# A change to a kernel

A Trainium2 kernel in raw Bass. Each change is traced through the code before it is run; then its result is given, and at the end why.

## The kernel

This version passes the check below. Parts that the changes do not touch are left out, as marked.

~~~python
from contextlib import ExitStack
import numpy as np
import concourse.bass as bass
from concourse import mybir
F32 = mybir.dt.float32
F32R = mybir.dt.float32r
BF16 = mybir.dt.bfloat16
I32 = mybir.dt.int32
ALU = mybir.AluOpType
ACT = mybir.ActivationFunctionType
AX = mybir.AxisListType
P = 128
TOK = 1024
DIM = 512
NT = TOK // P
# ... lines 16 to 21 stand in the diff
        self.x_tok = self.sb("x_tok", [P, NT, DIM], F32)
        self.x_feat = self.sb("x_feat", [P, KC, TOK], F32)
        self.ident = self.sb("ident", [P, P], F32)
        self.stats = self.sb("ln_stats", [P, NT, 6], F32)
        self.mean_var = self.sb("ln_mean_var", [P, NT, 2], F32)
# ... lines 27 to 32 stand in the diff
    def sb(self, name, shape, dt, ctx=None):
        return (ctx or self.ctx).enter_context(self.nc.sbuf_tensor(name, shape, dt))
    def sem(self, name):
        return self.ctx.enter_context(self.nc.semaphore(name))
class Tail:
    NAMES = ("out_ready", "out_taken", "ln_step", "var_ready", "std_ready", "normed", "transposed", "feat_ready")
    def __init__(self, chip, out_bank, tr_bank, last=False):
        self.c, self.out_bank, self.tr_bank, self.last = chip, out_bank, tr_bank, last
        (self.out_ready, self.out_taken, self.ln_step, self.var_ready, self.std_ready, self.normed,
         self.transposed, self.feat_ready) = chip.tail_sems
        self.base = NT * chip.tails
        chip.tails += 1
    def dve(self, dve, t, bias=None):
        c, nc = self.c, self.c.nc
        row = c.x_tok[:, t, :]
        def step(ins):
            c.ln_count += 1
            ins.then_inc(self.ln_step, 1)
            dve.wait_ge(self.ln_step, c.ln_count)
        dve.wait_ge(self.out_ready, self.base + t + 1)
        if bias is None:
            nc.vector.tensor_tensor(row, row, self.out_bank[t % 2][:, :], ALU.add).then_inc(self.out_taken, 1)
            dve.wait_ge(self.out_taken, self.base + t + 1)
        else:
            nc.vector.tensor_tensor(row, row, self.out_bank[t % 2][:, :], ALU.add).then_inc(self.out_taken, 1)
            dve.wait_ge(self.out_taken, self.base + t + 1)
            step(nc.vector.tensor_tensor(row, row, bias[:, :], ALU.add))
        step(nc.vector.bn_stats(c.stats[:, t, :], row))
        nc.vector.bn_aggr(c.mean_var[:, t, :], c.stats[:, t, :]).then_inc(self.var_ready, 1)
        dve.wait_ge(self.std_ready, self.base + t + 1)
        step(nc.vector.reciprocal(c.rstd[:, t:t + 1], c.std[:, t:t + 1]))
        nc.vector.tensor_scalar(row, row, c.mean_var[:, t, 0:1], c.rstd[:, t:t + 1],
                                ALU.subtract, ALU.mult).then_inc(self.normed, 1)
    def act_std(self, act, t):
        c, nc = self.c, self.c.nc
        act.wait_ge(self.var_ready, self.base + t + 1)
        nc.scalar.activation(c.std[:, t:t + 1], c.mean_var[:, t, 1:2], ACT.Sqrt,
                             bias=c.eps[:, 0:1]).then_inc(self.std_ready, 1)
    def act_copy(self, act, t):
        c, nc = self.c, self.c.nc
        act.wait_ge(self.transposed, self.base + t + 1)
        src = self.tr_bank[t % 2][:, :].rearrange("p (k n) -> p k n", k=KC)
        nc.scalar.copy(c.x_feat[:, :, t * P:(t + 1) * P], src).then_inc(self.feat_ready, 1)
    def act(self, act):
        for t in range(NT):
            self.act_std(act, t)
            if t and not self.last:
                self.act_copy(act, t - 1)
        if not self.last:
            self.act_copy(act, NT - 1)
            act.wait_ge(self.feat_ready, self.base + NT)
    def pe(self, pe, t):
        c, nc = self.c, self.c.nc
        if self.last:
            return
        pe.wait_ge(self.normed, self.base + t + 1)
        if t >= 2:
            pe.wait_ge(self.feat_ready, self.base + t - 1)
        for k in range(KC):
            ins = nc.tensor.transpose(self.tr_bank[t % 2][:, k * P:(k + 1) * P],
                                      c.x_tok[:, t, k * P:(k + 1) * P], c.ident[:, :])
        ins.then_inc(self.transposed, 1)
def each_tile(eng, tiles, body):
    body(0, 0, True)
    body(1, 1, True)
    if tiles >= 4:
        with eng.Fori(1, tiles // 2) as i:
            body(2 * i, 0, False)
            body(2 * i + 1, 1, False)
    if tiles % 2:
        body(tiles - 1, 0, False)
def setup(c, x_tok_dram, x_feat_dram):
    nc = c.nc
    c.eps = c.sb("eps", [P, 1], F32)
    loaded, ready, zeroed = c.sem("x_loaded"), c.sem("const_ready"), c.sem("ident_zeroed")
    with nc.Block() as block:
        @block.sync
        def _(sp):
            sp.dma_start(c.x_feat[:, :, :], x_feat_dram.rearrange("(k p) n -> p k n", p=P)).then_inc(loaded, 16)
            sp.dma_start(c.x_tok[:, :, :], x_tok_dram.rearrange("(t p) n -> p t n", p=P)).then_inc(loaded, 16)
            sp.wait_ge(loaded, 32)
        @block.gpsimd
        def _(pool):
            nc.gpsimd.memset(c.eps[:, :], EPS)
            nc.gpsimd.memset(c.ident[:, :], 0.0).then_inc(zeroed, 1)
            pool.wait_ge(zeroed, 1)
# ... lines 119 to 152 stand in the diff
                if scale is not None:
# ... lines 154 to 276 stand in the diff
    tiles = a["L0_w"].shape[0]
# ... lines 278 to 286 stand in the diff
        proj_loaded, small_loaded = c.sem("series_proj_loaded"), c.sem("series_small_loaded")
        fuse_loaded, projected = c.sem("series_fuse_loaded"), c.sem("series_projected")
# ... lines 289 to 295 stand in the diff
            sp.dma_start(w_fuse[:, :, :], a["L0_fuse"]).then_inc(fuse_loaded, 16)
        def project(pe):
            pe.wait_ge(proj_loaded, 16)
            for which in range(2):
                for half in range(2):
                    for k in range(KC):
                        ins = nc.tensor.matmul(c.bank[4 + 2 * which + half][:, :], w_proj[:, which, k, :],
                                               c.x_feat[:, k, half * HALF:(half + 1) * HALF],
                                               start=k == 0, stop=k == KC - 1)
            ins.then_inc(projected, 1)
        def series(pe, t, bank):
            if t == 0:
                pe.wait_ge(fuse_loaded, 16)
                pe.wait_ge(step, G + 5)
            for m in range(G + 1):
# ... lines 311 to 317 stand in the diff
            count = 0
            def then(ins):
                nonlocal count
                count += 1
                ins.then_inc(step, 1)
                dve.wait_ge(step, count)
# ... lines 324 to 330 stand in the diff
                nc.vector.tensor_copy(terms[:, 0, cols], c.bank[4 + half][:, :])
                then(nc.vector.tensor_scalar(delta[:, cols], c.bank[6 + half][:, :], point[:, 0:1], None,
                                             ALU.subtract))
            then(nc.vector.tensor_scalar(keep[:, :], delta[:, :], THD, None, ALU.is_le))
            then(nc.vector.scalar_tensor_tensor(keep[:, :], delta[:, :], -THD, keep[:, :], ALU.is_ge, ALU.mult))
            dve.wait_ge(ratio_ready, 1)
            for m in range(1, G + 1):
                then(nc.vector.scalar_tensor_tensor(terms[:, m, :], terms[:, m - 1, :], ratio[:, m - 1:m],
                                                    delta[:, :], ALU.mult, ALU.mult))
# ... lines 340 to 346 stand in the diff
        pe.wait_ge(tail.out_taken, tail.base + t - 1)
    for k in range(chunks):
        ins = nc.tensor.matmul(tail.out_bank[t % 2][:, :], c.x_feat[:, k, t * P:(t + 1) * P], w[:, k, :],
                               start=k == 0, stop=k == chunks - 1)
    ins.then_inc(tail.out_ready, 1)
def merged_lora(c, a):
    nc = c.nc
    E, R, K = 8, 64, P
    RC = E * R // P
    with ExitStack() as own:
        def sb(n, shape):
            return c.sb(f"lora_{n}", shape, F32, own)
        def sem(n):
            return c.sem(f"lora_{n}")
# ... lines 361 to 367 left out
        tail = Tail(c, c.bank[4:6], c.bank[6:8])
# ... lines 369 to 372 left out
        with nc.Block() as block:
# ... lines 374 to 414 left out
            def _(dve):
# ... lines 416 to 422 left out
                nc.vector.tensor_scalar(mean[:, :], mean[:, :], 1.0 / TOK, None, ALU.mult).then_inc(mean_ready, 1)
# ... lines 424 to 435 left out
                for r in range(RC):
                    for h in range(P // R):
                        rows, expert = slice(h * R, (h + 1) * R), r * (P // R) + h
# ... lines 439 to 447 left out
def single_key_attention(c, a):
    nc = c.nc
    KV, PER = 8, 4
    with ExitStack() as own:
        def sb(n, shape):
            return c.sb(f"single_{n}", shape, F32, own)
        def sem(n):
            return c.sem(f"single_{n}")
        wv, wo = sb("wv", [P, KV, DIM]), sb("wo", [P, KV, PER, DIM])
        pair, wo_sum, w_eff = sb("pair", [P, 2, DIM]), sb("wo_sum", [P, KV, DIM]), sb("w_eff", [P, KC, DIM])
        tail = Tail(c, c.bank[4:6], c.bank[6:8])
        wv_loaded, wo_loaded = sem("wv_loaded"), [sem(f"wo_loaded{g}") for g in range(KV)]
        paired, summed, merged, eff_ready = sem("paired"), sem("summed"), sem("merged"), sem("eff_ready")
# ... lines 461 to 469 stand in the diff
                for g in range(KV):
                    pe.wait_ge(summed, g + 1)
                    for i in range(KC):
                        ins = nc.tensor.matmul(c.bank[i][:, :], wv[:, g, i * P:(i + 1) * P], wo_sum[:, g, :],
# ... lines 474 to 476 left out
                for t in range(NT):
                    product_tiles(c, pe, tail, w_eff, t)
                    if t:
                        tail.pe(pe, t - 1)
# ... lines 481 to 489 stand in the diff
                        dve.wait_ge(summed, g)
                    nc.vector.tensor_tensor(pair[:, :, :], wo[:, g, 0:2, :], wo[:, g, 2:4, :], ALU.add)\
                        .then_inc(paired, 1)
                    dve.wait_ge(paired, g + 1)
# ... lines 494 to 496 left out
                for i in range(KC):
                    ins = nc.vector.tensor_copy(w_eff[:, i, :], c.bank[i][:, :])
                ins.then_inc(eff_ready, 1)
                for t in range(NT):
                    tail.dve(dve, t)
def two_loras(c, a):
    nc = c.nc
    R, SCALING = 64, 16 / 64
    with ExitStack() as own:
        def sb(n, shape):
            return c.sb(f"two_{n}", shape, F32, own)
        def sem(n):
            return c.sem(f"two_{n}")
        base, w_eff, bias = sb("base", [P, KC, DIM]), sb("w_eff", [P, KC, DIM]), sb("bias", [P, DIM])
        low, high = sb("low", [R, 2, DIM]), sb("high", [R, 2, DIM])
        low_sum, high_sum = sb("low_sum", [R, DIM]), sb("high_sum", [R, DIM])
        tail = Tail(c, c.bank[4:6], c.bank[6:8])
        loaded, summed, delta_ready, eff_ready = sem("loaded"), sem("summed"), sem("delta"), sem("eff")
        base_loaded = sem("base_loaded")
        with nc.Block() as block:
            @block.sync
            def _(sp):
                sp.dma_start(low[:, :, :], a["L2_low"]).then_inc(loaded, 16)
                sp.dma_start(high[:, :, :], a["L2_high"]).then_inc(loaded, 16)
                sp.dma_start(base[:, :, :], a["L2_base"]).then_inc(base_loaded, 16)
                sp.dma_start(bias[:, :], a["L2_bias"].partition_broadcast(P)).then_inc(base_loaded, 16)
# ... lines 523 to 538 left out
            def _(dve):
                dve.wait_ge(loaded, 32)
# ... lines 541 to 549 left out
C_DIM, C_DEPTH, C_FF = 64, 4, 256
class Rotation:
    LEVELS = 10
    def __init__(self, c, own):
# ... lines 554 to 564 left out
        self.loaded, self.step = c.sem("rot_loaded"), c.sem("rot_step")
# ... lines 566 to 568 left out
    def load(self, sp, a):
        sp.dma_start(self.par[:, :, :], a["L2_par"]).then_inc(self.loaded, 16)
    def act(self, act):
        nc, small = self.c.nc, self.small
        act.wait_ge(self.size_ready, 1)
        nc.scalar.activation(small[:, 5, :], small[:, 4, :], ACT.Sqrt).then_inc(self.root_ready, 1)
        act.wait_ge(self.size_ready, 2)
        nc.scalar.activation(self.decay[:, :], small[:, 6, :], ACT.Tanh).then_inc(self.decay_ready, 1)
    def dve(self, dve):
        nc, small, par = self.c.nc, self.small, self.par
        count = 0
        def then(ins):
            nonlocal count
            count += 1
            ins.then_inc(self.turn_step, 1)
            dve.wait_ge(self.turn_step, count)
        tt, ts, stt = nc.vector.tensor_tensor, nc.vector.tensor_scalar, nc.vector.scalar_tensor_tensor
        big, zero, re, im, size, root, length = (small[:, i, :] for i in range(7))
        dve.wait_ge(self.loaded, 16)
        then(stt(re, par[:, 0, :], -1.0, par[:, 0, :], ALU.mult, ALU.max))
        then(stt(im, par[:, 1, :], -1.0, par[:, 1, :], ALU.mult, ALU.max))
        then(tt(big, re, im, ALU.max))
        then(ts(zero, big, 0.0, None, ALU.is_equal))
        then(tt(length, big, zero, ALU.add))
        then(nc.vector.reciprocal(size, length))
        then(tt(re, par[:, 0, :], size, ALU.mult))
        then(tt(im, par[:, 1, :], size, ALU.mult))
        then(tt(re, re, zero, ALU.add))
        then(tt(size, re, re, ALU.mult))
        then(tt(root, im, im, ALU.mult))
        tt(size, size, root, ALU.add).then_inc(self.size_ready, 1)
        dve.wait_ge(self.root_ready, 1)
        then(tt(length, big, root, ALU.mult))
        nc.vector.tensor_copy(length, length).then_inc(self.size_ready, 1)
        then(nc.vector.reciprocal(size, root))
        then(tt(re, re, size, ALU.mult))
        then(tt(im, im, size, ALU.mult))
        then(tt(size, re, re, ALU.mult))
        then(tt(root, im, im, ALU.mult))
        then(tt(size, size, root, ALU.add))
        then(ts(size, size, -0.5, 1.5, ALU.mult, ALU.add))
        turn = self.turn
        then(tt(turn[:, 0, 0, :], re, size, ALU.mult))
        then(tt(turn[:, 0, 1, :], im, size, ALU.mult))
        for n in range(1, self.LEVELS):
            cos, sin = turn[:, n - 1, 0, :], turn[:, n - 1, 1, :]
            then(tt(re, cos, cos, ALU.mult))
            then(tt(im, sin, sin, ALU.mult))
            then(tt(turn[:, n, 0, :], re, im, ALU.subtract))
            then(stt(turn[:, n, 1, :], cos, 2.0, sin, ALU.mult, ALU.mult))
        nc.vector.tensor_copy(re, re).then_inc(self.turns_ready, 1)
    def pool(self, pool):
# ... lines 621 to 628 left out
        for half, (re, im, sign) in enumerate(((1.0, 0.0, 1.0), (0.0, 1.0, -1.0))):
            rows = slice(half * C_DIM, (half + 1) * C_DIM)
# ... lines 631 to 634 left out
        for level in range(self.LEVELS):
            n = 1 << level
            cos, sin = (self.turn[:, level, i, :].unsqueeze(2).to_broadcast([P, C_DEPTH, n]) for i in range(2))
            src, dst = slice(0, n), slice(n, 2 * n)
# ... lines 639 to 645 left out
        pool.wait_ge(self.loaded, 16)
# ... lines 647 to 651 left out
def conv_stack(c, a):
    nc, rot = c.nc, c.rot
    FT = C_FF // P
    LOW = C_DIM
    with ExitStack() as own:
        def sb(n, shape):
            return c.sb(f"conv_{n}", shape, F32, own)
        def sem(n):
            return c.sem(f"conv_{n}")
# ... lines 661 to 663 left out
        cols, col, last_cols = sb("cols", [P, C_DEPTH, 4 + FT]), sb("col", [P, 4 + FT]), sb("last_cols", [LOW, 2])
        rows = sb("rows", [P, 2 * C_DEPTH + 1, LOW])
# ... lines 666 to 668 left out
        h, centred, square = sb("h", [P, NT, LOW]), sb("centred", [P, NT, LOW]), sb("square", [P, NT, LOW])
# ... lines 670 to 673 left out
        normed2, hidden = sb("normed2", [LOW, TOK]), sb("hidden", [P, FT, TOK])
        tail = Tail(c, c.bank[4:6], c.bank[6:8])
        tr_bank, half_bank, ff_bank = c.bank[0:2], (c.bank[2], c.bank[7]), c.bank[3:7]
        HT = NT // 2
        loaded, const = sem("loaded"), sem("const")
# ... lines 679 to 682 left out
        w1_ready, ff_ready, hidden_ready, mlp_ready = sem("w1_ready"), sem("ff_ready"), sem("hidden"), sem("mlp")
        n2_ready, col_ready = sem("n2_ready"), sem("col_ready")
        LOADS = 16 * 10
        with nc.Block() as block:
            @block.sync
            def _(sp):
                for dst, src in ((w_in, "C_in"), (w_out, "C_out"), (w1_all, "C_w1"), (w2, "C_w2"), (cols, "C_cols"),
                                 (last_cols, "C_last")):
                    sp.dma_start(dst[:], a[src]).then_inc(loaded, 16)
                for i, src in enumerate(("C_b2", "C_sc")):
                    part = rows[:, i * C_DEPTH:(i + 1) * C_DEPTH, :]
                    sp.dma_start(part, a[src].partition_broadcast(P)).then_inc(loaded, 16)
                sp.dma_start(rows[:, 2 * C_DEPTH, :], a["C_bin"].partition_broadcast(P)).then_inc(loaded, 16)
                sp.dma_start(out_bias[:, :], a["C_bout"].partition_broadcast(P)).then_inc(loaded, 16)
            @block.gpsimd
            def _(pool):
# ... lines 699 to 701 left out
                nc.gpsimd.affine_select(out=fold[:, :], in_=fold[:, :], compare_op=ALU.not_equal, fill=1.0,
                                        base=0, pattern=[[-1, LOW]], channel_multiplier=1).then_inc(const, 1)
                pool.wait_ge(const, 3)
                nc.gpsimd.affine_select(out=fold[:, :], in_=fold[:, :], compare_op=ALU.not_equal, fill=1.0,
                                        base=-LOW, pattern=[[-1, LOW]], channel_multiplier=1).then_inc(const, 1)
                pool.wait_ge(const, 4)
                pool.wait_ge(loaded, LOADS)
# ... lines 709 to 711 left out
                def root(n):
                    for half in range(2):
                        tiles = slice(half * HT, (half + 1) * HT)
# ... lines 715 to 717 left out
                def prepare(i, first):
# ... lines 719 to 723 left out
                    nc.gpsimd.tensor_copy(col[:, :], cols[:, i, :]).then_inc(col_ready, 1)
# ... lines 725 to 731 left out
            def _(pe):
                pe.wait_ge(loaded, LOADS)
# ... lines 734 to 872 left out
HEADS, HD = 32, 16
PAIRS = HEADS // 2
SPLIT = 3 * 2 * HD
SHIFTED = SPLIT + 4
# ... lines 877 to 938 left out
def causal_attention(c, a):
# ... lines 940 to 944 left out
    with ExitStack() as own:
        def sb(n, shape, dt=F32, scope=own):
            return c.sb(f"mqa_{n}", shape, dt, scope)
        def sem(n):
            return c.sem(f"mqa_{n}")
# ... lines 950 to 959 left out
        rows = sb("rows", [4 * PAIRS, 2, P], F32R)
# ... lines 961 to 965 left out
        turn_bank, out_bank = c.bank[6], c.bank[7]
# ... lines 967 to 976 left out
        turned, out_ready, added = sem("turned"), sem("out_ready"), sem("added")
# ... lines 978 to 981 left out
        with nc.Block() as block:
            @block.sync
            def _(sp):
                for dst, src in ((wq, "A_wq"), (wk, "A_wk"), (bq, "A_bq"), (bk, "A_bk")):
                    sp.dma_start(dst[:], a[src]).then_inc(w_loaded, 16)
                sp.dma_start(wo[:, :, :], a["A_wo"]).then_inc(wo_loaded, 16)
                sp.dma_start(bo[:, :], a["A_bo"].partition_broadcast(P)).then_inc(wo_loaded, 16)
                for m in range(KC):
                    sp.wait_ge(q_split, 2 * m + 2)
                    for j in range(4):
                        src = slice(32 * j, 32 * j + 32)
# ... lines 993 to 1003 left out
            def _(pool):
# ... lines 1005 to 1008 left out
                nc.gpsimd.affine_select(out=ident_b[:, :], in_=ident_b[:, :], compare_op=ALU.not_equal, fill=1.0,
                                        base=0, pattern=[[-1, P]], channel_multiplier=1)
                nc.gpsimd.affine_select(out=hide_k[:, :], in_=hide_k[:, :], compare_op=ALU.is_ge, fill=HIDE,
                                        base=0, pattern=[[-1, P]], channel_multiplier=1)
                nc.gpsimd.affine_select(out=hide_q[:, :, :], in_=hide_q[:, :, :], compare_op=ALU.is_ge, fill=HIDE,
                                        base=0, pattern=[[0, 4], [1, P]], channel_multiplier=-1).then_inc(const, 1)
            @block.tensor
            def _(pe):
# ... lines 1017 to 1042 left out
                for event in plan:
# ... lines 1044 to 1047 left out
                    if kind == "max":
                        _, _, n, heads, lo, width = event
# ... lines 1050 to 1106 left out
                    elif kind == "project":
# ... lines 1108 to 1115 left out
                        ins.then_inc(out_ready, 1)
# ... lines 1117 to 1122 left out
            def _(act):
                act.wait_ge(w_loaded, 64)
                for head in range(2):
                    for half in range(2):
                        part, bank = slice(half * HALF, (half + 1) * HALF), c.bank[4 + 2 * head + half]
# ... lines 1128 to 1140 left out
                for event in plan:
# ... lines 1142 to 1150 left out
                    elif kind == "value" and event[4]:
# ... lines 1152 to 1156 left out
                        nc.scalar.copy(o_sb[:, unit % 4, :], value_bank[unit % 2][:, 0:P]).then_inc(o_copied, 1)
                    elif kind == "shift_rows":
# ... lines 1159 to 1161 left out
                        nc.scalar.copy(rows[:, i % 2, :], turn_bank[0:4 * PAIRS, 0:P]).then_inc(turn_taken, 1)
                    elif kind == "turn":
                        act.wait_ge(turned, i + 1)
                        if i >= 2:
                            act.wait_ge(out_ready, i - 1)
# ... lines 1167 to 1177 left out
            def _(dve):
# ... lines 1179 to 1185 left out
                last = slice(SPLIT, SHIFTED)
# ... lines 1187 to 1191 left out
                for head in range(2):
                    for half in range(2):
                        part, bank = slice(half * HALF, (half + 1) * HALF), c.bank[4 + 2 * head + half]
                        dve.wait_ge(k_rounded, 2 * head + half + 1)
                        stt(keys[mid, head, part], bank[mid, :], bk[mid, head:head + 1],
                            keys[mid, head, part].bitcast(F32), ALU.add, ALU.subtract).then_inc(k_split, 1)
                for n in range(2 * KC):
                    m, half = divmod(n, 2)
                    part = slice(half * HALF, (half + 1) * HALF)
                    dve.wait_ge(q_rounded, n + 1)
                    stt(q_lo[:, m % 2, part], c.bank[n % 4], bq[:, m:m + 1],
                        q_hi[:, m % 2, part].bitcast(F32), ALU.add, ALU.subtract).then_inc(q_split, 1)
# ... lines 1204 to 1208 left out
                for event in plan:
# ... lines 1210 to 1213 left out
                    if kind == "max":
                        _, _, n, heads, lo, width = event
# ... lines 1216 to 1220 left out
                    elif kind == "shift":
# ... lines 1222 to 1233 left out
                        stt(low, found, -1.0, high.bitcast(F32), ALU.mult, ALU.subtract).then_inc(shift_ready, 1)
                    elif kind == "heads":
# ... lines 1236 to 1241 left out
                        dst = attn[:, i % 2, g * P:(g + 1) * P].rearrange("p (j h d) -> p h j d", j=4, h=2)
                        tt(dst, parts[:, :, :, 0:HD], inv[:, :, :].unsqueeze(3).to_broadcast([P, 2, 4, HD]),
                           ALU.mult).then_inc(turn_taken, 1)
                    elif kind == "project":
                        dve.wait_ge(out_ready, i + 1)
                        if i == 0:
                            dve.wait_ge(wo_loaded, 32)
                        tt(row, row, out_bank, ALU.add).then_inc(added, 1)
# ... lines 1250 to 1258 left out
def only_rotation(c, a):
    with c.nc.Block() as block:
        @block.sync
        def _(sp):
            c.rot.load(sp, a)
        @block.vector
        def _(dve):
            c.rot.dve(dve)
        @block.scalar
        def _(act):
            c.rot.act(act)
        @block.gpsimd
        def _(pool):
            c.rot.pool(pool)
LAYERS = ["L0_attn", "L0_ffn", "L1_attn", "L1_ffn", "L2_attn", "L2_ffn", "L3_attn", "L3_ffn"]
def build(nc, a, out):
# ... lines 1275 to 1292 stand in the diff
            conv_stack(c, a)
        if "L2_ffn" in LAYERS:
            two_loras(c, a)
        if "L3_attn" in LAYERS:
            causal_attention(c, a)
        swiglu(c, "L3_ffn", a["L3_w"].shape[0], a["L3_w"],
               scale=[a["L3_scale_gate"], a["L3_scale_up"], a["L3_scale_down"]], last=out_rows)
def up_tiles(w, tiles):
    w = np.asarray(w)
    w = np.pad(w, ((0, 0), (0, tiles * P - w.shape[1])))
    return w.reshape(KC, P, tiles, P).transpose(2, 1, 0, 3).reshape(tiles, P, KC * P)
# ... lines 1304 to 1308 left out
def layout(v):
# ... lines 1310 to 1314 left out
    for n, k in (("z", "z"), ("s", "s")):
        g, u, d = (np.asarray(v[f"L1_ffn_{w}_{k}"]) for w in ("gate", "up", "down"))
        cols = lambda m: m.reshape(KC, 14, P).transpose(1, 0, 2).reshape(14, KC * P)
# ... lines 1318 to 1339 left out
    for head in range(2):
        for slot in range(3):
            at = 32 * slot + HD * head
# ... lines 1343 to 1373 left out
~~~

## The check

Each version is built for the chip and then run in the instruction-level simulator with its race detector on. The run must end, and the outputs must be finite and agree with the reference within bounds. A version can fail by a data race, a semaphore race, a deadlock, NaN or inf, wrong values, a read of memory that it has not written, or a refusal by the build. The simulator fills memory that was never written with NaN and refuses most reads of bytes that still belong to an earlier tile.

## Change 1, to the kernel above

~~~diff
--- before.py
+++ after.py
@@ -16,6 +16,8 @@
 KC = DIM // P
 HALF = 512
 EPS = 1e-5
+FFN_COUNTERS = ("x_hi", "x_lo", "w_hi", "w_lo", "gate_done", "up_done", "gated", "product", "wd_hi", "wd_lo",
+                "h_hi", "h_lo", "h_used", "dequantised")
 class Chip:
     def __init__(self, nc, ctx):
         self.nc, self.ctx = nc, ctx
@@ -27,6 +29,10 @@
         self.std = self.sb("ln_std", [P, NT], F32)
         self.rstd = self.sb("ln_rstd", [P, NT], F32)
         self.tail_sems = [self.sem(n) for n in Tail.NAMES]
+        self.ffn_sems = [self.sem("ffn_" + n) for n in FFN_COUNTERS]
+        self.ffn_loaded = [self.sem(f"ffn_loaded{i}") for i in range(2)]
+        self.ffn_base = {n: 0 for n in FFN_COUNTERS}
+        self.ffn_base["loaded"] = [0, 0]
         self.tails = self.ln_count = 0
         psum = ctx.enter_context(nc.psum_tensor("psum", [P, 8, 512], F32))
         self.bank = [psum[:, i, :] for i in range(8)]
@@ -119,34 +125,70 @@
             nc.gpsimd.affine_select(out=c.ident[:, :], in_=c.ident[:, :], compare_op=ALU.not_equal, fill=1.0,
                                     base=0, pattern=[[-1, P]], channel_multiplier=1).then_inc(ready, 1)
             pool.wait_ge(ready, 1)
+PASSES = ((0, 0), (0, 1), (1, 0))
 def swiglu(c, name, tiles, weights, zeros=None, scales=None, scale=None, down=None, last=None,
-           extra_loads=None, extra_dve=None, extra_pe=None, extra_act=None, extra_pool=None):
+           extra_loads=None, extra_dve=None, extra_pe=None, extra_act=None):
     nc = c.nc
     quantised = down is None
-    width = 2 * KC * P + (DIM if quantised else 0)
+    up_width = 2 * KC * P
+    width = up_width + (DIM if quantised else 0)
+    per = -(-tiles // 2)
+    groups = (range(0, per), range(per, tiles))
     with ExitStack() as own:
-        def sb(n, shape, dt):
-            return c.sb(f"{name}_{n}", shape, dt, own)
+        def sb(n, shape, dt, scope=own):
+            return c.sb(f"{name}_{n}", shape, dt, scope)
         def sem(n):
             return c.sem(f"{name}_{n}")
-        w_up = sb("w_up", [P, 2, width], F32)
         w_down = sb("w_down", [P, tiles, DIM], F32)
-        if quantised:
-            w_int = sb("w_int", [P, 2, width], I32)
-        if zeros is not None:
-            z_int = sb("z_int", [P, 2, width], I32)
-            s_all = sb("s_all", [P, 2, width], F32)
-        if scale is not None:
-            sc = sb("sc", [P, 3], F32)
-        gate = sb("gate", [P, 2, HALF], F32)
         hidden = sb("hidden", [P, tiles, TOK], F32)
+        with ExitStack() as up_stage:
+            x = sb("x", [P, 2, KC, TOK], F32R, up_stage)
+            w_up = sb("w_up", [P, 2, 2, up_width], F32R, up_stage)
+            stage = sb("stage", [P, 2, width], F32, up_stage)
+            w_int = stage.bitcast(I32) if quantised else stage
+            if zeros is not None:
+                z_int = sb("z_int", [P, width], I32, up_stage)
+                s_all = sb("s_all", [P, width], F32, up_stage)
+            if scale is not None:
+                sc = sb("sc", [P, 3], F32, up_stage)
+            gate = sb("gate", [P, HALF], F32, up_stage)
+        wd = sb("wd", [P, 2, tiles, DIM], F32R)
+        part_h = sb("part_h", [P, 2, 2, per, P], F32R)
         g_bank, u_bank = c.bank[0:2], c.bank[2:4]
         tail = Tail(c, c.bank[4:6], c.bank[6:8], last is not None)
-        loaded = [sem(f"loaded{i}") for i in range(2)]
-        scale_loaded, down_loaded = sem("scale_loaded"), sem("down_loaded")
-        centred, dequantised = sem("centred"), sem("dequantised")
-        gate_done, up_done = sem("gate_done"), sem("up_done")
-        gated, product, stored = sem("gated"), sem("product"), sem("stored")
+        base = c.ffn_base
+        (x_hi, x_lo, w_hi, w_lo, gate_done, up_done, gated, product, wd_hi, wd_lo, h_hi, h_lo, h_used,
+         dequantised) = c.ffn_sems
+        loaded = c.ffn_loaded
+        if not quantised:
+            down_loaded = sem("down_loaded")
+        if zeros is not None:
+            zs_loaded, centred = sem("zs_loaded"), sem("centred")
+        if scale is not None:
+            scale_loaded = sem("scale_loaded")
+        if last is not None:
+            stored = sem("stored")
+        def split_h(engine, t, g, part):
+            src = hidden[:, groups[g].start:groups[g].stop, t * P:(t + 1) * P]
+            n, u = len(groups[g]), 2 * t + g
+            if part == 0:
+                if t and g == 0:
+                    engine.wait_ge(h_used, base["h_used"] + t)
+                elif t:
+                    engine.wait_ge(tail.out_ready, tail.base + t)
+                nc.scalar.copy(part_h[:, g, 0, 0:n, :], src).then_inc(h_hi, 1)
+            else:
+                engine.wait_ge(h_hi, base["h_hi"] + u + 1)
+                nc.vector.tensor_tensor(part_h[:, g, 1, 0:n, :], src, part_h[:, g, 0, 0:n, :].bitcast(F32),
+                                        ALU.subtract).then_inc(h_lo, 1)
+        def split_w_down(engine, g, part):
+            for f in groups[g]:
+                if part == 0:
+                    nc.scalar.copy(wd[:, 0, f, :], w_down[:, f, :]).then_inc(wd_hi, 1)
+                else:
+                    engine.wait_ge(wd_hi, base["wd_hi"] + f + 1)
+                    nc.vector.tensor_tensor(wd[:, 1, f, :], w_down[:, f, :], wd[:, 0, f, :].bitcast(F32),
+                                            ALU.subtract).then_inc(wd_lo, 1)
         with nc.Block() as block:
             @block.sync
             def _(sp):
@@ -154,123 +196,175 @@
                     for i, s in enumerate(scale):
                         sp.dma_start(sc[:, i:i + 1], s.partition_broadcast(P)).then_inc(scale_loaded, 16)
                 def load(f, slot, first):
-                    if not first and quantised:
-                        sp.wait_ge(dequantised, f - 1)
-                    elif not first:
-                        sp.wait_ge(up_done, 2 * f - 2)
-                    dst = w_int if quantised else w_up
-                    sp.dma_start(dst[:, slot, :], weights[f]).then_inc(loaded[slot], 16)
+                    if not first:
+                        sp.wait_ge(w_lo, base["w_lo"] + f - 1)
+                    sp.dma_start(w_int[:, slot, :], weights[f]).then_inc(loaded[slot], 16)
                     if zeros is not None:
-                        sp.dma_start(z_int[:, slot, :], zeros[f].partition_broadcast(P)).then_inc(loaded[slot], 16)
-                        sp.dma_start(s_all[:, slot, :], scales[f].partition_broadcast(P)).then_inc(loaded[slot], 16)
-                def load_all(f, slot, first):
-                    load(f, slot, first)
+                        if not (first and slot == 0):
+                            sp.wait_ge(dequantised, base["dequantised"] + f)
+                        sp.dma_start(z_int[:, :], zeros[f].partition_broadcast(P)).then_inc(zs_loaded, 16)
+                        sp.dma_start(s_all[:, :], scales[f].partition_broadcast(P)).then_inc(zs_loaded, 16)
                     if first and slot == 1 and extra_loads is not None:
                         extra_loads(sp)
                     if first and slot == 1 and not quantised:
                         sp.dma_start(w_down[:, :, :], down).then_inc(down_loaded, 16)
-                each_tile(sp, tiles, load_all)
+                each_tile(sp, tiles, load)
                 if last is not None:
                     for t in range(NT):
                         sp.wait_ge(tail.normed, tail.base + t + 1)
                         sp.dma_start(last[t], c.x_tok[:, t, :]).then_inc(stored, 16)
                     sp.wait_ge(stored, 16 * NT)
-            if extra_pool is not None:
-                block.gpsimd(extra_pool)
             @block.tensor
             def _(pe):
                 if extra_pe is not None:
                     extra_pe[0](pe)
                 def gate_and_up(f, slot, first):
-                    if quantised:
-                        pe.wait_ge(dequantised, f + 1)
-                    else:
-                        pe.wait_ge(loaded[slot], 8 * (f - slot) + 16)
-                    for half in range(2):
-                        if not (first and slot == 0):
-                            pe.wait_ge(product, 2 * f + half - 1)
+                    pe.wait_ge(w_lo, base["w_lo"] + f + 1)
+                    for half in range(2):
+                        if first and slot == 0:
+                            pe.wait_ge(x_lo, base["x_lo"] + half + 1)
+                        else:
+                            pe.wait_ge(product, base["product"] + 2 * f + half - 1)
                         for which, bank, done in ((0, g_bank, gate_done), (1, u_bank, up_done)):
                             for k in range(KC):
                                 at = (which * KC + k) * P
-                                ins = nc.tensor.matmul(bank[half][:, :], w_up[:, slot, at:at + P],
-                                                       c.x_feat[:, k, half * HALF:(half + 1) * HALF],
-                                                       start=k == 0, stop=k == KC - 1)
+                                for n, (w_part, x_part) in enumerate(PASSES):
+                                    ins = nc.tensor.matmul(bank[half][:, :], w_up[:, slot, w_part, at:at + P],
+                                                           x[:, x_part, k, half * HALF:(half + 1) * HALF],
+                                                           start=k == 0 and n == 0, stop=k == KC - 1 and n == 2)
                             ins.then_inc(done, 1)
                 each_tile(pe, tiles, gate_and_up)
-                if not quantised:
-                    pe.wait_ge(down_loaded, 16)
-                pe.wait_ge(product, 2 * tiles)
                 for t in range(NT):
                     if t >= 2:
                         pe.wait_ge(tail.out_taken, tail.base + t - 1)
-                    rows = slice(t * P, (t + 1) * P)
                     if extra_pe is not None:
                         extra_pe[1](pe, t, tail.out_bank[t % 2])
-                    for f in range(tiles):
-                        ins = nc.tensor.matmul(tail.out_bank[t % 2][:, :], hidden[:, f, rows], w_down[:, f, :],
-                                               start=f == 0 and extra_pe is None, stop=f == tiles - 1)
-                    ins.then_inc(tail.out_ready, 1)
-                    if t:
-                        tail.pe(pe, t - 1)
+                    for g in range(2):
+                        pe.wait_ge(h_lo, base["h_lo"] + 2 * t + g + 1)
+                        for f in groups[g]:
+                            if t == 0:
+                                pe.wait_ge(wd_lo, base["wd_lo"] + f + 1)
+                            for n, (h_part, w_part) in enumerate(PASSES):
+                                ins = nc.tensor.matmul(tail.out_bank[t % 2][:, :],
+                                                       part_h[:, g, h_part, f - groups[g].start, :],
+                                                       wd[:, w_part, f, :],
+                                                       start=f == 0 and n == 0 and extra_pe is None,
+                                                       stop=f == tiles - 1 and n == 2)
+                        ins.then_inc(h_used if g == 0 else tail.out_ready, 1)
+                        if g == 0 and t:
+                            tail.pe(pe, t - 1)
                 tail.pe(pe, NT - 1)
             @block.scalar
             def _(act):
                 if extra_act is not None:
                     extra_act(act)
-                if scale is not None:
-                    act.wait_ge(scale_loaded, 16 * len(scale))
-                def silu(f, slot, first):
-                    for half in range(2):
-                        act.wait_ge(gate_done, 2 * f + half + 1)
-                        if not (first and slot == 0):
-                            act.wait_ge(product, 2 * f + half - 1)
-                        nc.scalar.activation(gate[:, half, :], g_bank[half][:, :], ACT.Silu).then_inc(gated, 1)
-                each_tile(act, tiles, silu)
-                tail.act(act)
+                for half in range(2):
+                    cols = slice(half * HALF, (half + 1) * HALF)
+                    nc.scalar.copy(x[:, 0, :, cols], c.x_feat[:, :, cols]).then_inc(x_hi, 1)
+                def split_w_up(f, slot, first):
+                    if quantised:
+                        act.wait_ge(dequantised, base["dequantised"] + f + 1)
+                    else:
+                        act.wait_ge(loaded[slot], base["loaded"][slot] + 8 * (f - slot) + 16)
+                    if not first:
+                        act.wait_ge(up_done, base["up_done"] + 2 * f - 2)
+                    nc.scalar.copy(w_up[:, slot, 0, :], stage[:, slot, 0:up_width]).then_inc(w_hi, 1)
+                def silu(f, fresh=False):
+                    for half in range(2):
+                        act.wait_ge(gate_done, base["gate_done"] + 2 * f + half + 1)
+                        if not (fresh and half == 0):
+                            act.wait_ge(product, base["product"] + 2 * f + half)
+                        nc.scalar.activation(gate[:, :], g_bank[half][:, :], ACT.Silu).then_inc(gated, 1)
+                def tile(f, slot, first):
+                    silu(f, first and slot == 0)
+                    split_w_up(f + 2, slot, False)
+                split_w_up(0, 0, True)
+                split_w_up(1, 1, True)
+                each_tile(act, tiles - 2, tile)
+                silu(tiles - 2)
+                silu(tiles - 1)
+                act.wait_ge(product, base["product"] + 2 * tiles)
+                if not quantised:
+                    act.wait_ge(down_loaded, 16)
+                for g in range(2):
+                    split_h(act, 0, g, 0)
+                    split_w_down(act, g, 0)
+                split_h(act, 1, 0, 0)
+                for t in range(NT):
+                    if t + 1 < NT:
+                        split_h(act, t + 1, 1, 0)
+                    tail.act_std(act, t)
+                    if t + 2 < NT:
+                        split_h(act, t + 2, 0, 0)
+                    if t and not tail.last:
+                        tail.act_copy(act, t - 1)
+                if not tail.last:
+                    tail.act_copy(act, NT - 1)
+                    act.wait_ge(tail.feat_ready, tail.base + NT)
             @block.vector
             def _(dve):
                 if scale is not None:
                     dve.wait_ge(scale_loaded, 16 * len(scale))
-                def dequantise(f, slot, first):
-                    n = 2 * KC * P
-                    dve.wait_ge(loaded[slot], (8 if zeros is None else 24) * (f - slot + 2))
-                    if not first:
-                        dve.wait_ge(up_done, 2 * f - 2)
-                    if zeros is None:
-                        nc.vector.tensor_scalar(w_up[:, slot, 0:n // 2], w_int[:, slot, 0:n // 2],
-                                                sc[:, 0:1], None, ALU.mult)
-                        nc.vector.tensor_scalar(w_up[:, slot, n // 2:n], w_int[:, slot, n // 2:n],
-                                                sc[:, 1:2], None, ALU.mult)
-                        nc.vector.tensor_scalar(w_down[:, f, :], w_int[:, slot, n:width], sc[:, 2:3], None,
+                def split_w_up(f, slot, first):
+                    if zeros is not None:
+                        dve.wait_ge(loaded[slot], base["loaded"][slot] + 8 * (f - slot) + 16)
+                        dve.wait_ge(zs_loaded, 32 * f + 32)
+                        nc.vector.tensor_tensor(stage[:, slot, :], w_int[:, slot, :], z_int[:, :],
+                                                ALU.subtract).then_inc(centred, 1)
+                        dve.wait_ge(centred, f + 1)
+                        nc.vector.tensor_tensor(w_down[:, f, :], stage[:, slot, up_width:width],
+                                                s_all[:, up_width:width], ALU.mult)
+                        nc.vector.tensor_tensor(stage[:, slot, 0:up_width], stage[:, slot, 0:up_width],
+                                                s_all[:, 0:up_width], ALU.mult).then_inc(dequantised, 1)
+                    elif quantised:
+                        dve.wait_ge(loaded[slot], base["loaded"][slot] + 8 * (f - slot) + 16)
+                        for i in range(2):
+                            at = slice(i * KC * P, (i + 1) * KC * P)
+                            nc.vector.tensor_scalar(stage[:, slot, at], w_int[:, slot, at], sc[:, i:i + 1], None,
+                                                    ALU.mult)
+                        nc.vector.tensor_scalar(w_down[:, f, :], w_int[:, slot, up_width:width], sc[:, 2:3], None,
                                                 ALU.mult).then_inc(dequantised, 1)
-                        return
-                    nc.vector.tensor_tensor(w_up[:, slot, :], w_int[:, slot, :], z_int[:, slot, :],
-                                            ALU.subtract).then_inc(centred, 1)
-                    dve.wait_ge(centred, f + 1)
-                    nc.vector.tensor_tensor(w_down[:, f, :], w_up[:, slot, n:width], s_all[:, slot, n:width],
-                                            ALU.mult)
-                    nc.vector.tensor_tensor(w_up[:, slot, 0:n], w_up[:, slot, 0:n], s_all[:, slot, 0:n],
-                                            ALU.mult).then_inc(dequantised, 1)
+                    dve.wait_ge(w_hi, base["w_hi"] + f + 1)
+                    nc.vector.tensor_tensor(w_up[:, slot, 1, :], stage[:, slot, 0:up_width],
+                                            w_up[:, slot, 0, :].bitcast(F32), ALU.subtract).then_inc(w_lo, 1)
                 def multiply(f):
                     for half in range(2):
-                        dve.wait_ge(gated, 2 * f + half + 1)
-                        dve.wait_ge(up_done, 2 * f + half + 1)
-                        nc.vector.tensor_tensor(hidden[:, f, half * HALF:(half + 1) * HALF], gate[:, half, :],
+                        dve.wait_ge(gated, base["gated"] + 2 * f + half + 1)
+                        dve.wait_ge(up_done, base["up_done"] + 2 * f + half + 1)
+                        nc.vector.tensor_tensor(hidden[:, f, half * HALF:(half + 1) * HALF], gate[:, :],
                                                 u_bank[half][:, :], ALU.mult).then_inc(product, 1)
                 def tile(f, slot, first):
                     multiply(f)
-                    if quantised:
-                        dequantise(f + 2, slot, False)
-                if quantised:
-                    dequantise(0, 0, True)
-                    dequantise(1, 1, True)
+                    split_w_up(f + 2, slot, False)
+                split_w_up(0, 0, True)
+                for half in range(2):
+                    dve.wait_ge(x_hi, base["x_hi"] + half + 1)
+                    cols = slice(half * HALF, (half + 1) * HALF)
+                    nc.vector.tensor_tensor(x[:, 1, :, cols], c.x_feat[:, :, cols], x[:, 0, :, cols].bitcast(F32),
+                                            ALU.subtract).then_inc(x_lo, 1)
+                split_w_up(1, 1, True)
                 if extra_dve is not None:
                     extra_dve(dve)
                 each_tile(dve, tiles - 2, tile)
                 multiply(tiles - 2)
                 multiply(tiles - 1)
+                for g in range(2):
+                    split_h(dve, 0, g, 1)
+                    split_w_down(dve, g, 1)
+                split_h(dve, 1, 0, 1)
                 for t in range(NT):
+                    if t + 1 < NT:
+                        split_h(dve, t + 1, 1, 1)
                     tail.dve(dve, t)
+                    if t + 2 < NT:
+                        split_h(dve, t + 2, 0, 1)
+    for counter, times in (("x_hi", 2), ("x_lo", 2), ("w_hi", tiles), ("w_lo", tiles), ("gate_done", 2 * tiles),
+                           ("up_done", 2 * tiles), ("gated", 2 * tiles), ("product", 2 * tiles),
+                           ("wd_hi", tiles), ("wd_lo", tiles), ("h_hi", 2 * NT), ("h_lo", 2 * NT),
+                           ("h_used", NT), ("dequantised", tiles if quantised else 0)):
+        base[counter] += times
+    for slot in range(2):
+        base["loaded"][slot] += 16 * len(range(slot, tiles, 2))
 def gradient_ffn(c, a):
     nc = c.nc
     G, GRAD_ORDER_MIN, THD = 6, 4, 2.5
@@ -278,9 +372,10 @@
     with ExitStack() as own:
         def sb(n, shape):
             return c.sb(f"series_{n}", shape, F32, own)
-        w_proj = sb("w_proj", [P, 2, KC, P])
+        with ExitStack() as before_terms:
+            w_proj = c.sb("series_w_proj", [P, 2, KC, P], F32, before_terms)
+        terms = sb("terms", [P, G + 1, TOK])
         w_fuse = sb("w_fuse", [P, G + 1, DIM])
-        terms = sb("terms", [P, G + 1, TOK])
         delta, keep = sb("delta", [P, TOK]), sb("keep", [P, TOK])
         point, disc = sb("point", [P, 1]), sb("disc", [P, G])
         diff, ratio = sb("diff", [P, G]), sb("ratio", [P, G])
@@ -289,7 +384,6 @@
         diff_ready, ratio_ready = c.sem("series_diff_ready"), c.sem("series_ratio_ready")
         step = c.sem("series_step")
         def loads(sp):
-            c.rot.load(sp, a)
             sp.dma_start(w_proj[:, :, :, :], a["L0_proj"]).then_inc(proj_loaded, 16)
             sp.dma_start(point[:, :], a["L0_point"]).then_inc(small_loaded, 16)
             sp.dma_start(disc[:, :], a["L0_disc"].partition_broadcast(P)).then_inc(small_loaded, 16)
@@ -311,7 +405,6 @@
                 nc.tensor.matmul(bank[:, :], terms[:, m, t * P:(t + 1) * P], w_fuse[:, m, :],
                                  start=m == 0, stop=False)
         def ratios(act):
-            c.rot.act(act)
             act.wait_ge(diff_ready, 2)
             nc.scalar.activation(ratio[:, :], diff[:, :], ACT.Exp).then_inc(ratio_ready, 1)
         def make_terms(dve):
@@ -324,7 +417,6 @@
             dve.wait_ge(small_loaded, 32)
             nc.vector.tensor_scalar(diff[:, 0:1], disc[:, 0:1], -1.0, None, ALU.mult).then_inc(diff_ready, 1)
             nc.vector.tensor_tensor(diff[:, 1:G], disc[:, 0:G - 1], disc[:, 1:G], ALU.subtract).then_inc(diff_ready, 1)
-            c.rot.dve(dve)
             dve.wait_ge(projected, 1)
             for half in range(2):
                 cols = slice(half * HALF, (half + 1) * HALF)
@@ -340,7 +432,7 @@
                 if m == GRAD_ORDER_MIN + 1:
                     then(nc.vector.tensor_tensor(terms[:, m, :], terms[:, m, :], keep[:, :], ALU.mult))
         swiglu(c, "L0_attn", tiles, a["L0_w"], down=a["L0_down"], extra_loads=loads, extra_dve=make_terms,
-               extra_pe=(project, series), extra_act=ratios, extra_pool=c.rot.pool)
+               extra_pe=(project, series), extra_act=ratios)
 def product_tiles(c, pe, tail, w, t, chunks=KC):
     nc = c.nc
     if t >= 2:
@@ -461,9 +553,11 @@
         with nc.Block() as block:
             @block.sync
             def _(sp):
+                c.rot.load(sp, a)
                 sp.dma_start(wv[:, :, :], a["L1_wv"]).then_inc(wv_loaded, 16)
                 for g in range(KV):
                     sp.dma_start(wo[:, g, :, :], a["L1_wo"][g]).then_inc(wo_loaded[g], 16)
+            block.gpsimd(c.rot.pool)
             @block.tensor
             def _(pe):
                 pe.wait_ge(wv_loaded, 16)
@@ -481,9 +575,11 @@
                 tail.pe(pe, NT - 1)
             @block.scalar
             def _(act):
+                c.rot.act(act)
                 tail.act(act)
             @block.vector
             def _(dve):
+                c.rot.dve(dve)
                 for g in range(KV):
                     dve.wait_ge(wo_loaded[g], 16)
                     if g:
@@ -1275,18 +1371,17 @@
     with ExitStack() as ctx:
         c = Chip(nc, ctx)
         setup(c, a["x_tok"], a["x_feat"])
-        c.rot_scope = ExitStack()
-        c.rot = Rotation(c, c.rot_scope)
-        with c.rot_scope:
-            if "L0_attn" in LAYERS:
-                gradient_ffn(c, a)
-            else:
-                only_rotation(c, a)
+        if "L0_attn" in LAYERS:
+            gradient_ffn(c, a)
         out_rows = out.rearrange("(t p) n -> t p n", p=P)
         if "L0_ffn" in LAYERS:
             merged_lora(c, a)
-        if "L1_attn" in LAYERS:
-            single_key_attention(c, a)
+        with ExitStack() as scope:
+            c.rot = Rotation(c, scope)
+            if "L1_attn" in LAYERS:
+                single_key_attention(c, a)
+            elif "L2_attn" in LAYERS:
+                only_rotation(c, a)
         if "L1_ffn" in LAYERS:
             swiglu(c, "L1_ffn", a["L1_w"].shape[0], a["L1_w"], zeros=a["L1_z"], scales=a["L1_s"])
         if "L2_attn" in LAYERS:
~~~

### Trace

1. The diff, in order.
 - Constants and `Chip`: 14 shared FFN semaphores, two `ffn_loaded`, and Python bases in `ffn_base`.
 - `swiglu` buffers: `x`, `w_up` (F32R hi/lo), `stage`, `z_int`, `s_all`, `sc` and a single `gate` go into a scope that closes. `wd` and `part_h` are then allocated over it. `extra_pool` goes.
 - `swiglu` sync: `load` waits on `w_lo`, and on `dequantised` for the single z/s buffer.
 - `swiglu` tensor: three passes per product, with waits on `w_lo`, `x_lo`, `product`, `h_lo` and `wd_lo`.
 - `swiglu` scalar: `extra_act`, then the x split, the weight split, silu, the h split and the tail.
 - `swiglu` vector: `split_w_up(0)`, the x low part, `split_w_up(1)`, `extra_dve`, then tiles, h splits and tail.
 - Bases advance at the end.
 - `gradient_ffn`: `terms` lies over `w_proj`, and the rotation calls go.
 - `single_key_attention` and `build`: the rotation moves to L1_attn.

2. Counter bases. With 11 tiles as an example, `each_tile(tiles - 2)` gives bodies 0, 1, then `Fori(1, 4)` for 2 to 7, then 8. The calls `split_w_up(f + 2)` therefore cover 2 to 10. `loaded[0]` rises 16 × 6 = 96 and `loaded[1]` 16 × 5 = 80, equal to `16 * len(range(slot, tiles, 2))`. For f = 2, slot 0, the wait is 8·2 + 16 = 32, the second load. The counts agree.

3. Does reuse of `stage` or `w_up` race? `load(f)` waits `w_lo` ≥ f − 1, so tile f − 2 has been split low, and that follows its hi copy through `w_hi`. ScalarE writes `w_up[:, slot, 0]` for f after `up_done` ≥ 2f − 2, which is all of tile f − 2. VectorE writes part 1 after that `w_hi`. No unordered pair remains here.

4. The single `gate`: silu(f, 0) waits `product` ≥ 2f and silu(f, 1) waits 2f + 1, so each write follows the product that read the previous contents. TensorE rewrites bank `half` after `product` ≥ 2f + half − 1, the product of tile f − 1 in that bank. This closes for f = 1 (1, 2) and f = 10 (19, 20).

5. Do `wd` and `part_h` overwrite live bytes of the closed scope? ScalarE first writes them after `act.wait_ge(product, base["product"] + 2 * tiles)`. By then every `up_done` has arrived, every `w_lo` has been met by TensorE, and the last `gate` read carries the last `product` increment. VectorE writes its halves only after `h_hi` or `wd_hi`. The overlay is ordered.

6. The z/s buffer: `load(1)` waits `dequantised` ≥ 1 before overwriting `z_int` and `s_all`; that increment sits on the last instruction reading `s_all`, after `centred` covered `z_int`. VectorE waits `zs_loaded` ≥ 32f + 32. Ordered.

7. `terms` over `w_proj`: `w_proj` is 2·4·128·4 = 4096 bytes and `terms` 28672. The last reader is the matmul carrying `projected`, and VectorE runs `dve.wait_ge(projected, 1)` before `tensor_copy(terms[:, 0, cols], ...)`. The overlay itself closes.

8. Start-up order in the first `swiglu` call, L0_attn, with `down=a["L0_down"]`, hence `quantised` False, and `zeros` None. Suspicion: can the callbacks, which kept their positions only partly, block the new split chain?
 ScalarE's stream opens with `if extra_act is not None: extra_act(act)`. That is `ratios`, whose first line is now `act.wait_ge(diff_ready, 2)`. Only after it come the `nc.scalar.copy(x[:, 0, :, cols], ...)` pair and `split_w_up(0, 0, True)`, which increments `w_hi`.

9. VectorE's stream in the same call. `scale` is None, so it starts with `split_w_up(0, 0, True)`. With `zeros` None and `quantised` False both branches are skipped, and the first instruction is `dve.wait_ge(w_hi, base["w_hi"] + f + 1)`, a wait for `w_hi` ≥ 1. Then come the waits for `x_hi`, then `split_w_up(1, 1, True)`, and only then `extra_dve(dve)`, which is `make_terms`.

10. Who increments `diff_ready`? The printed lines are in `make_terms`: `nc.vector.tensor_scalar(diff[:, 0:1], ...).then_inc(diff_ready, 1)` and `nc.vector.tensor_tensor(diff[:, 1:G], ...).then_inc(diff_ready, 1)`. Both are on VectorE, behind the wait of step 9.
 `w_hi` is incremented only by `nc.scalar.copy(w_up[:, slot, 0, :], ...)` on ScalarE, behind the wait of step 8. At the start `base["w_hi"]` is 0 and the semaphore 0, so no earlier call supplies it; L0_attn is the first user. The Trainium skill's architecture overview says each engine has its own instruction stream and program counter and that engines synchronize only through semaphores, so a wait holds back what follows it on that engine.
 ScalarE thus waits for `diff_ready` = 2 at value 0, and VectorE waits for `w_hi` = 1 at value 0.

11. Can another engine break the circle? Sync loads tiles 0 and 1, then `extra_loads` and `w_down`, then waits for `w_lo` ≥ 1, a VectorE increment. TensorE runs `project`, increments `projected`, then waits for `w_lo` ≥ 1. GpSimd has no body in this block now. Neither `diff_ready` nor `w_hi` moves. In the old version the unquantised VectorE stream had no dequantise calls and reached `extra_dve` at once; that path is gone.

12. Other places, briefly. The `series` wait `step` ≥ G + 5 = 11 matches 2 + 2 + 6 + 1 increments. Operand legality: F32R outputs come from ScalarE and VectorE in SBUF, PSUM stays F32, and `x_feat` is read as F32.
 The rotation in `single_key_attention`: its load, pool, act and dve calls sit together, with `rot.dve` first on VectorE and `rot.act` first on ScalarE. The `rot.act` waits on `size_ready` are fed by `rot.dve` with nothing of the attention in front.

13. Space in L0_attn depends on the tile count, which is not printed. With 11 tiles, in bytes:
 - `Chip` and `eps`: 16384 + 16384 + 512 + 192 + 64 + 32 + 32 + 4 = 33604.
 - Series: 28672 + 14336 + 4096 + 4096 + 76 = 51276.
 - `w_down` and `hidden`: 22528 + 45056 = 67584.
 - Closing scope: 32768 + 16384 + 8192 + 2048 = 59392, above `wd` + `part_h` = 45056 + 12288 = 57344.
 
 The sum is 211856 against about 208 KiB. It fits under that assumption, and the printed lines give no ground for a refusal. L1_ffn with 14 tiles: 33604 + 86016 + 75776 = 195396.

14. Weighing. The buffer overlays and counters close on every check above. The start-up circle, ScalarE in `ratios` on `diff_ready` and VectorE in `split_w_up(0)` on `w_hi`, holds on every schedule and is met in the first layer, before any output exists. A refusal for space is possible through the unseen tile counts. The forecast is a deadlock.

Verdict before the run: it deadlocks (chance of passing: 3 in 100).

### Result

The version deadlocked.

~~~text
DeadlockException: Deadlock detected!
simulate(): machine quiescent with 24 timeline(s) still parked — deadlock:
  core 0 I-11003: parked on SemWait { wait: SyncWait { sync_type: semaphore, id: 111, ant_name: Some("ffn_w_lo"), wait_mode: sem_ge_reg, wait_value: None, wait_reg: Some("SP_tmp_94") }, receive_overhead_ns: 0 }
  core 0 I-1182: parked on SemWait { wait: SyncWait { sync_type: semaphore, id: 96, ant_name: Some("barrier_Pool_Activation_PE_DVE_SP_gather"), wait_mode: sem_ge_imm, wait_value: Some(4), wait_reg: None }, receive_overhead_ns: 8 }
  core 0 I-132: parked on SemWait { wait: SyncWait { sync_type: semaphore, id: 111, ant_name: Some("ffn_w_lo"), wait_mode: sem_ge_imm, wait_value: Some(1), wait_reg: None }, receive_overhead_ns: 12 }
  core 0 I-735: parked on SemWait { wait: SyncWait { sync_type: semaphore, id: 131, ant_name: Some("series_diff_ready"), wait_mode: sem_ge_imm, wait_value: Some(2), wait_reg: None }, receive_overhead_ns: 8 }
  core 0 I-906: parked on SemWait { wait: SyncWait { sync_type: semaphore, id: 110, ant_name: Some("ffn_w_hi"), wait_mode: sem_ge_imm, wait_value: Some(1), wait_reg: None }, receive_overhead_ns: 7 }
[cut]
~~~

## Trying a fix

Steps 8 to 10 found this circle. ScalarE is parked on `series_diff_ready` >= 2, VectorE on `ffn_w_hi` >= 1; two waits for `ffn_w_lo` follow from them, and the list is cut. ScalarE's splits must precede `extra_act`, matching VectorE's order.

~~~diff
--- before.py
+++ after.py
@@ -257,6 +257,4 @@
             @block.scalar
             def _(act):
-                if extra_act is not None:
-                    extra_act(act)
                 for half in range(2):
                     cols = slice(half * HALF, (half + 1) * HALF)
@@ -281,4 +279,6 @@
                 split_w_up(0, 0, True)
                 split_w_up(1, 1, True)
+                if extra_act is not None:
+                    extra_act(act)
                 each_tile(act, tiles - 2, tile)
                 silu(tiles - 2)
~~~

The x copies and both weight splits need only the inputs and the first two loads, so `w_hi` reaches 2 and VectorE enters `make_terms`, which supplies `diff_ready`. ScalarE then supplies `ratio_ready` before its first silu. No count or allocation changes. The h splits and tail waits also close in order. What remains is a fault the early stop hid, in the accuracy of the three passes or in the rotation's left-out lines. Chance of passing: 87 in 100.

The patched version passed the check.

The pass confirms that the new order on ScalarE ends the circle, and that no second fault the check can see lay behind it; that covers the accuracy and the rotation, which the forecast left open. The version was not run on a chip. The patch cures the fault, adds no wait and gives up no part of the change. Its two hunks form one move. Calling `extra_dve` before VectorE's `split_w_up(0, 0, True)` is another place to mend, untested. The "must" in the text before the patch is therefore too strong: moving ScalarE's splits is one way to break the circle.

## Why change 1 failed

The rule is that two in-order streams must not each wait for an increment that the other has queued behind its own wait. It comes from the separate instruction streams of step 10.

`ratios` with its wait also stands in the passing kernel. There the unquantised VectorE stream had no dequantise calls, so it reached `extra_dve` at once.

A chip would hang too (not run there): the Trainium skill's page on debugging hangs lists an unsatisfiable set of semaphore waits as a cause.

The trace in hindsight. The forecast was right. Steps 8 to 10 decided it by laying out both streams and finding the sole source of `diff_ready` and of `w_hi`; step 11 rightly predicted Sync and TensorE waiting on `w_lo`, as I-11003 and I-132 likely show. Recounted: `series` needs 11 and gets 2 + 2 + 6 + 1; the two space sums are 211856 and 195396. The tile count 11 in steps 2 and 13 is an assumption for L0_attn, since the weight shape is not printed, while 14 for L1_ffn matches the reshape in `layout`. The L1_ffn sum in step 13 counts nothing for `Rotation`, which is built before that call and which `conv_stack` uses after it; its allocations are not printed, so that sum may be short. The failing build reached the simulator, and the patched version, which allocates nothing more, passed, so the doubt about space is settled.

To carry over. When a change puts a new cross-engine wait ahead of a callback on one engine, list what each engine's callback waits for and check that its source does not sit behind a wait on work queued after that callback.
